# Two modulated transformer layers with quantised weights, routed experts and low-rank adapters

A Trainium2 kernel in raw Bass, and a series of changes to it. Each change is traced through the code, then its result is given.

The kernel keeps X for 1024 tokens in SBUF and runs four normalisations, attention, an expert stage and two MLP passes, with float32r operands held as a rounded part (HH, FH, WRH) and a remainder (HL, FL, WRL). Each normalisation passes from vector statistics to a scalar square root, vector scaling into XN, tensor transposes, scalar rounding into HH and a vector subtraction into HL. Quantised weights arrive as 50 pieces: the sync engine loads CODE and SCALE, the scalar engine makes seven ramps a piece, the vector engine adds them in ACC, and GpSimd multiplies by the scale and splits the result. Matmul jobs take the eight PSUM banks in turn, with s_mm counting finished jobs and s_free counting drained ones. All ordering between engines comes from semaphore counts and from each engine's own program order.

## The inputs

The reference program's inputs, by name, type and shape:

~~~text
L0_attn_x: float32 [2, 512, 512]
L0_attn_wq: float32 [512, 512]
L0_attn_wk: float32 [512, 128]
L0_attn_wv: float32 [512, 128]
L0_attn_wo: float32 [512, 512]
L0_ffn_A_w: float32 [512, 512]
L0_ffn_B_w: float32 [512, 512]
L0_ffn_Wq_w: float32 [16, 512]
L0_ffn_keys: float32 [64, 16]
L0_c: float32 [2, 512]
L0_wmod: float32 [512, 3072]
L1_attn_codes_attn: int32 [4, 512, 512]
L1_attn_scales_attn: float32 [4, 512, 8]
L1_attn_codes_gu: int32 [2, 1792, 512]
L1_attn_scales_gu: float32 [2, 1792, 8]
L1_attn_codes_down: int32 [512, 1792]
L1_attn_scales_down: float32 [512, 28]
L1_attn_lora_A_h: float32 [6, 16, 512]
L1_attn_lora_A_down: float32 [16, 1792]
L1_attn_lora_B_attn: float32 [4, 512, 16]
L1_attn_lora_B_gu: float32 [2, 1792, 16]
L1_attn_lora_B_down: float32 [512, 16]
L1_ffn_gate_q: int32 [1792, 512]
L1_ffn_gate_absmax: float32 [14336]
L1_ffn_up_q: int32 [1792, 512]
L1_ffn_up_absmax: float32 [14336]
L1_ffn_down_q: int32 [512, 1792]
L1_ffn_down_absmax: float32 [14336]
L1_c: float32 [2, 512]
L1_wmod: float32 [512, 3072]
~~~

## The kernel

This version passes the check below. Parts that the changes do not touch are left out, as marked.

~~~python
from contextlib import ExitStack
import numpy as np
import concourse.bass as bass
from concourse import mybir
F32 = mybir.dt.float32
F32R = mybir.dt.float32r
BF16 = mybir.dt.bfloat16
I32 = mybir.dt.int32
ALU = mybir.AluOpType
ACT = mybir.ActivationFunctionType
AX_X = mybir.AxisListType.X
P = 128
B, S, D = 2, 512, 512
T = B * S
NT = T // P
TB = S // P
KC = D // P
HEADS, GROUPS = 32, 8
HD = D // HEADS
REP = HEADS // GROUPS
KVW = GROUPS * HD
EXPERTS, RANK, TOPK = 64, 8, 16
ROUTER = 16
MLP = 1792
MC = MLP // P
LR = 16
EPS = 1e-5
MASKED = -1e30
COLS = [0, 1, 3, 4]
FIRST = [0, 1]
OTHER_ROWS = [(0, j) for j in range(2, 6)] + [(1, j) for j in range(6)]
RAMP = [
# ... lines 33 to 41 left out
PLANES = [7, 1, 2, 3, 4, 5, 6]
PW = 1024
LBW = 256
N_QKV, N_O = 6, 2
GU0, DN0 = 8, 22
GU1, DN1 = 29, 43
PIECES = 50
PIECES_AT = {2: (0, 1), 5: (2,), 7: (3,), 10: (4,), 12: (5,)}
STACKS = 3
RING = 3
AHEAD = 3
HEADS0_AT = [40, 44, 48, 52]
def ramp_at(n):
    if not 0 <= n < B * GROUPS * TB or n % 4 == 3:
        return None
    return divmod(n // 4 * 3 + n % 4, 8)
PROJECTIONS = [key for b in range(B) for key in [("q", b, h) for h in range(REP)] + [("vt", b), ("k", b), ("v", b)]]
def row_after(i):
    return OTHER_ROWS[i:i + 1]
def column_after(i):
    return [row for row in (row_after(i - 1) if i else []) if row[1] in COLS]
# ... lines 63 to 69 left out
    def gates(name):
        for b in range(B):
            jobs.append(((name, b), 0))
    def norm(n):
        for b in range(B):
            for c in range(KC):
                jobs.append((("norm", n, b, c), 1))
# ... lines 77 to 125 left out
def build(nc, a, out):
    jobs = job_list()
    J = {key: n for n, (key, _) in enumerate(jobs)}
    CAST = {}
# ... lines 130 to 132 left out
    with ExitStack() as ctx:
        def sem(name):
            return ctx.enter_context(nc.semaphore(name))
# ... lines 136 to 144 left out
        X = sb("X", [P, NT, D], F32)
        MR = sb("MR", [P, D], F32)
        gab0 = at[0]
        GAB = sb("GAB", [P, B, D], F32)
        MCOL = sb("MCOL", [P, 2, 4, KC, B], F32)
# ... lines 150 to 157 left out
        CT = sb("CT", [P, 2, KC, B], F32)
        ST6 = sb("ST6", [P, NT, 6], F32)
        MV = sb("MV", [P, NT, 2], F32)
        RS = sb("RS", [P, NT], F32)
        SD = sb("SD", [P, NT], F32)
        MX = sb("MX", [P, 2, REP], F32)
        MG = sb("MG", [P, 3, REP], F32)
        HH = sb("HH", [P, KC, T], F32R)
        HL = sb("HL", [P, KC, T], F32R)
        dec0 = at[0]
        CODE = sb("CODE", [P, 2, PW], I32)
        SCALE = sb("SCALE", [P, 2, PW], F32)
        PL = sb("PL", [P, 3, PW], F32)
        ACC = sb("ACC", [P, 2, PW], F32)
        wf0 = at[0]
        WF = sb("WF", [P, 2, PW + LBW], F32)
        R0 = at[0]
        K = 1024
        WM = sb("WM", [P, 3, KC, D], F32, dec0)
        WQKVF = sb("WQKVF", [P, KC, D + 2 * KVW], F32, dec0 + 24 * K)
        WQKVH = sb("WQKVH", [P, KC, D + 2 * KVW], F32R, R0 + 48 * K)
        WQKVL = sb("WQKVL", [P, KC, D + 2 * KVW], F32R, R0 + 60 * K)
        SCT = sb("SCT", [P, 2, KC, 32], F32, wf0)
        MRT = sb("MRT", [P, 2, D], F32, gab0)
        MRG = sb("MRG", [P, 4, D], F32, dec0 + 24 * K)
        GR = sb("GR", [P, D], F32, R0 + 72 * K)
        VT = sb("VT", [P, S], F32, R0 + 74 * K)
        FH = sb("FH", [P, KC, T], F32R, R0)
        FL = sb("FL", [P, KC, T], F32R, R0 + 16 * K)
        KH = sb("KH", [P, T], F32R, R0 + 32 * K)
        KL = sb("KL", [P, T], F32R, R0 + 36 * K)
        V = sb("V", [P, NT, GROUPS, 2, HD], F32, R0 + 40 * K)
        QS = sb("QS", [P, STACKS, REP, S], F32R, R0 + 76 * K)
        KS = sb("KS", [P, STACKS, S], F32R, dec0 + 40 * K)
        PT = sb("PT", [P, 2, TB, REP, P], F32, R0 + 48 * K)
        DG = sb("DG", [P, 2, REP, P], F32R, R0 + 64 * K)
        OT = sb("OT", [P, 2, S], F32, R0 + 68 * K)
        WT = [sb("WT0", [P, PW], F32, R0 + 72 * K), sb("WT1", [P, PW], F32, wf0)]
        NUM = sb("NUM", [P, KC, T], F32, dec0 - 32 * K)
        DEN = sb("DEN", [P, KC, T], F32, dec0 - 16 * K)
        WOF = sb("WOF", [P, KC, D], F32, dec0)
        ATF = sb("ATF", [P, KC, D], F32, dec0 + 8 * K)
        BTF = sb("BTF", [P, KC, D], F32, dec0 + 16 * K)
        WOH = sb("WOH", [P, KC, D], F32R, R0 + 48 * K)
        WOL = sb("WOL", [P, KC, D], F32R, R0 + 56 * K)
        ATH = sb("ATH", [P, KC, D], F32R, R0 + 64 * K)
        ATL = sb("ATL", [P, KC, D], F32R, R0 + 72 * K)
        BTH = sb("BTH", [P, KC, D], F32R, R0 + 80 * K)
        BTL = sb("BTL", [P, KC, D], F32R, R0 + 88 * K)
        RQF = sb("RQF", [P, KC, P], F32, wf0)
        RQH = sb("RQH", [P, KC, P], F32R, wf0 + 2 * K)
        RQL = sb("RQL", [P, KC, P], F32R, wf0 + 4 * K)
        KEYS = sb("KEYS", [ROUTER, EXPERTS], F32, wf0 + 6 * K)
        RQ = sb("RQ", [ROUTER, T], F32, R0)
        SCO = sb("SCO", [P, NT, EXPERTS], F32, R0 + 4 * K)
        SC1 = sb("SC1", [P, NT, EXPERTS], F32, R0 + 6 * K)
        SC2 = sb("SC2", [P, NT, EXPERTS], F32, R0 + 8 * K)
        EX = sb("EX", [P, NT, EXPERTS], F32, R0 + 10 * K)
        T8 = sb("T8", [P, NT, 2, 8], F32, R0 + 12 * K)
        NMX = sb("NMX", [P, NT], F32, R0 + 13 * K)
        SUM = sb("SUM", [P, NT], F32, R0 + 13 * K + 64)
        RSUM = sb("RSUM", [P, NT], F32, R0 + 13 * K + 128)
        GATE = sb("GATE", [P, NT, EXPERTS], F32, R0 + 96 * K)
        WSQ = sb("WSQ", [P, 2, PW], F32, R0 + 32 * K)
        WSO = sb("WSO", [P, 2, PW], F32, R0 + 56 * K)
        WQH = sb("WQH", [P, KC, D], F32R, R0 + 48 * K)
        WQL = sb("WQL", [P, KC, D], F32R, R0 + 56 * K)
        W2H = sb("W2H", [P, KC, D], F32R, R0 + 64 * K)
        W2L = sb("W2L", [P, KC, D], F32R, R0 + 72 * K)
        TL = sb("TL", [P, T], F32R, R0 + 86 * K)
        LF = sb("LF", [P, KC * P + D], F32, wf0)
        LQ = sb("LQ", [P, 2, KC * P + D], F32R, R0 + 32 * K)
        LOA = sb("LOA", [P, 2, KC * P], F32R, R0 + 80 * K)
        LOB = sb("LOB", [P, 2, D], F32R, R0 + 90 * K)
        LGA = sb("LGA", [P, 2, KC * P], F32R, R0 + 94 * K)
        X1T = sb("X1T", [P, S], F32, R0 + 44 * K)
        HID = sb("HID", [P, MC, T], F32, R0)
        WRH = sb("WRH", [P, RING, PW + LBW], F32R, R0 + 56 * K)
        WRL = sb("WRL", [P, RING, PW + LBW], F32R, R0 + 71 * K)
        SG = sb("SG", [P, 2, S], F32, R0 + 90 * K)
        TDH = sb("TDH", [P, T], F32R, R0 + 86 * K)
        TDL = sb("TDL", [P, T], F32R, R0 + 90 * K)
        LDBF = sb("LDBF", [P, D], F32, R0 + 96 * K)
        LDA = sb("LDA", [P, MC, 2 * LR], F32, R0 + 98 * K)
        LDBH = sb("LDBH", [P, D], F32R, R0 + 94 * K)
        LDBL = sb("LDBL", [P, D], F32R, R0 + 96 * K)
        assert R0 + 100 * K <= nc.sbuf_usable_end, (R0, nc.sbuf_usable_end)
        XN = [sb(f"XN{n}", [P, 4, D], F32, R0 + off * K) for n, off in enumerate((40, 40, 40, 0))]
        PS = ctx.enter_context(nc.psum_tensor("PS", [P, 8, 512], F32))
        def bank(key):
            return J[key] % 8
# ... lines 249 to 288 left out
        s_ex = sem("router_exponentials_ready")
        s_code = [sem(f"codes_loaded_{i}") for i in range(2)]
        s_scale = [sem(f"scales_loaded_{i}") for i in range(2)]
        s_plane = sem("ramps_ready")
        s_used = sem("ramps_added")
        s_r0 = sem("first_ramps_ready")
        s_r0g = sem("first_ramps_ready_by_gpsimd")
        s_wf = sem("pieces_scaled")
        s_wh = sem("pieces_rounded")
        s_wl = sem("pieces_split")
        s_lora = [sem(f"lora_loaded_{i}") for i in range(3)]
        s_ldw = sem("lora_down_loaded")
        s_ph = sem("projection_weights_rounded")
# ... lines 302 to 315 left out
        class Chain:
            def __init__(self, eng, s):
                self.eng, self.s, self.n = eng, s, 0
            def __call__(self, ins):
                self.n += 1
                ins.then_inc(self.s, 1)
                self.eng.wait_ge(self.s, self.n)
        block = ctx.enter_context(nc.Block())
        GU_START = {0: GU0, 1: GU1}
        DN_START = {0: DN0, 1: DN1}
        HS_N = {0: 0, 1: MC}
        def slot(p):
            return (p - GU0) % RING
        def ring_no(p):
            return p - GU0 + 1
        def STC(n):
            return n * (TB * (TB + 1) // 2)
        def load_piece(sp, p):
            if p == 0:
                sp.wait_ge(s_mm, J["modrow", 1, 5] + 1)
            if p == N_QKV:
                sp.wait_ge(s_w0l, 1)
                sp.wait_ge(s_w0p, 3)
            if p >= 2:
                sp.wait_ge(s_plane, 7 * (p - 1))
                wait_first_ramp(sp, p - 2)
            sp.dma_start(CODE[:, p % 2], a["CODES"][p]).then_inc(s_code[p % 2], 16)
            if p >= 2:
                sp.wait_ge(s_wf, p - 1)
            for half in range(2):
                sp.dma_start(SCALE[64 * half:64 * half + 64, p % 2],
                             a["SCALES"][p, half:half + 1, :].to_broadcast([64, PW])).then_inc(s_scale[p % 2], 16)
# ... lines 348 to 353 left out
        def scale_loads(p):
            n = sum(2 + (GU0 <= q < DN0) for q in range(p % 2, p + 1, 2))
            return 16 * n
        def o_ramps(t):
            return [divmod(8 * N_QKV + 2 * t + i, 8) for i in range(2)]
        def projection_ramps(i):
            jobs_n = 2 * B * (KC + 1)
            first, last = (8 * AHEAD * x // jobs_n for x in (i, i + 1))
            return [divmod(8 * GU0 + step, 8) for step in range(first, last)]
# ... lines 363 to 386 left out
        def copy_heads(act, n):
            act.wait_ge(s_pv, TB * (n + 1))
            if n >= 2:
                act.wait_ge(s_num[n % 2], 128 * (n // 2))
            nc.scalar.activation(OT[:, n % 2], PS[:, 7], ACT.Copy).then_inc(s_ot, 1)
        def weights_used(eng, p):
            for n in range(2):
                if GU_START[n] <= p < DN_START[n]:
                    eng.wait_ge(s_mm, J["gu", n, p - GU_START[n], B - 1, 1] + 1)
                elif DN_START[n] <= p < DN_START[n] + MC // 2:
                    hidden_used(eng, n, 2 * (p - DN_START[n]) + 1)
        def hidden_used(eng, n, k):
            if k < MC - 1:
                eng.wait_ge(s_hsu, (MC - 1) * n + k + 1)
            else:
                eng.wait_ge(s_mm, J["down", n, NT - 1] + 1)
        def tile_transposed(eng, u):
            g, ti = divmod(u, TB)
            if ti < TB - 1:
                eng.wait_ge(s_xnu, (TB - 1) * g + ti + 1)
            else:
                eng.wait_ge(s_mm, J["norm", g // B, g % B, KC - 1] + 1)
        def ramp_by_gpsimd(p):
            return GU1 + AHEAD <= p < DN1 + AHEAD
        def wait_first_ramp(eng, p):
            same = [q for q in range(p + 1) if ramp_by_gpsimd(q) == ramp_by_gpsimd(p)]
            eng.wait_ge(s_r0g if ramp_by_gpsimd(p) else s_r0, len(same))
        def by_vector(n, k):
            return n == 1 and k % 2 == 0
        def hidden_is_split(eng, n, k):
            if by_vector(n, k):
                eng.wait_ge(s_hsv, k // 2 + 1)
            else:
                eng.wait_ge(s_hsl, MC * n + k + 1 if n == 0 else MC + k // 2 + 1)
        @block.sync
        def _(sp):
            sp.dma_start(CT[:], a["CT"]).then_inc(s_c, 16)
            for l in range(2):
                for j in range(6):
                    n = 6 * l + j
                    if n == len(FIRST):
                        sp.dma_start(WQKVF[:, :, 0:D], a["WQ"].rearrange("(c p) n -> p c n", p=P)).then_inc(s_wqkv, 16)
                    if n >= 3:
                        key = ("modrow", (n - 3) // 6, (n - 3) % 6)
                        sp.wait_ge(s_mm, J[key] + 1)
                    sp.dma_start(WM[:, n % 3], a[f"WM{l}"].rearrange("(c p) n -> p c n", p=P)[:, :, j * D:(j + 1) * D]
                                 ).then_inc(s_wm[n % 3], 16)
            for n in range(B * GROUPS + STACKS):
                if n >= STACKS:
                    move_out(sp, n - STACKS)
                if n < B * GROUPS:
                    load_stack(sp, n)
                for p in PIECES_AT.get(n, ()):
                    load_piece(sp, p)
                if n == B * GROUPS + STACKS - 2:
                    sp.wait_ge(s_wf, N_QKV)
                    sp.dma_start(WOF[:], a["WO"].rearrange("(c p) n -> p c n", p=P)).then_inc(s_wo, 16)
            for dst, name in ((ATF, "AT"), (BTF, "BT")):
                sp.dma_start(dst[:], a[name].rearrange("(c p) n -> p c n", p=P)).then_inc(s_l0w, 16)
            for p in range(N_QKV, PIECES):
                load_piece(sp, p)
            sp.wait_ge(s_out, 16 * NT)
        @block.gpsimd
        def _(pool):
# ... lines 451 to 459 left out
            def scale_piece(p):
                pool.wait_ge(s_used, 7 * (p + 1))
                pool.wait_ge(s_scale[p % 2], scale_loads(p))
                acc, sc = ACC[:, p % 2], SCALE[:, p % 2]
                if p < N_QKV:
                    dst = WT[p] if p < 2 else acc
                    if p < 2:
                        nc.gpsimd.tensor_tensor(dst[:], acc, sc, ALU.mult).then_inc(s_wf, 1)
                    else:
                        link(nc.gpsimd.tensor_tensor(acc, acc, sc, ALU.mult))
                elif p < GU0:
                    if p == N_QKV:
                        pool.wait_ge(s_mm, J["wo", NT - 1] + 1)
                    nc.gpsimd.tensor_tensor(WSO[:, p - N_QKV], acc, sc, ALU.mult).then_inc(s_wf, 1)
                else:
                    if p < GU0 + 2:
                        pool.wait_ge(s_pl, 5)
                    else:
                        pool.wait_ge(s_wl, ring_no(p) - 2)
                    nc.gpsimd.tensor_tensor(WF[:, p % 2, 0:PW], acc, sc, ALU.mult).then_inc(s_wf, 1)
# ... lines 480 to 493 left out
            for n in range(B * GROUPS * TB):
                pool.wait_ge(s_mx, 2 * n + 2)
                link(nc.gpsimd.tensor_scalar(MG[:, 0], MX[:, n % 2], 0.0, 2.0 ** -10, ALU.max, ALU.mult))
                link(nc.gpsimd.tensor_scalar(MG[:, 1], MX[:, n % 2], 1.0 - 2.0 ** -11, 0.0, ALU.mult, ALU.add))
                if n >= 1:
                    pool.wait_ge(s_dg, n)
                link(nc.gpsimd.tensor_tensor(MG[:, 2], MG[:, 0], MG[:, 1], ALU.add))
                if n >= 2:
                    done = STC((n - 2) // TB) + sum(i + 1 for i in range((n - 2) % TB + 1))
                    pool.wait_ge(s_st, done)
                nc.gpsimd.tensor_tensor(DG[:, n % 2], negid[:].unsqueeze(1).to_broadcast([P, REP, P]),
                                        MG[:, 2, :].unsqueeze(2).to_broadcast([P, REP, P]), ALU.mult
# ... lines 506 to 511 left out
            for i, (dst, raw, high) in enumerate(((RQL, RQF, RQH), (ATL, ATF, ATH), (BTL, BTF, BTH))):
                pool.wait_ge(s_w0h, i + 2)
                nc.gpsimd.tensor_tensor(dst[:], raw[:], high[:], ALU.subtract).then_inc(s_w0p, 1)
            for p in range(N_QKV, GU0):
                scale_piece(p)
            pool.wait_ge(s_ph, 1)
            nc.gpsimd.tensor_tensor(W2L[:].rearrange("p c n -> p (c n)"), WSO[:].rearrange("p a n -> p (a n)"),
                                    W2H[:].rearrange("p c n -> p (c n)"), ALU.subtract).then_inc(s_pl, 1)
            pool.wait_ge(s_ph, 2)
            pool.wait_ge(s_pl, 1)
            nc.gpsimd.tensor_tensor(WQL[:].rearrange("p c n -> p (c n)"), WSQ[:].rearrange("p a n -> p (a n)"),
                                    WQH[:].rearrange("p c n -> p (c n)"), ALU.subtract).then_inc(s_pl, 1)
            def split_piece(p):
                w = PW + (LBW if GU0 <= p < DN0 else 0)
                pool.wait_ge(s_wh, ring_no(p))
                nc.gpsimd.tensor_tensor(WRL[:, slot(p), 0:w], WF[:, p % 2, 0:w], WRH[:, slot(p), 0:w], ALU.subtract
                                        ).then_inc(s_wl, 1)
            def first_ramp(p):
                if p >= 2:
                    pool.wait_ge(s_wf, p - 1)
                pool.wait_ge(s_code[p % 2], 16 * (p // 2 + 1))
                nc.gpsimd.tensor_scalar(ACC[:, p % 2], CODE[:, p % 2], RAMP[0][0], RAMP[0][1], ALU.mult, ALU.add
                                        ).then_inc(s_r0g, 1)
            def step(p):
                if ramp_by_gpsimd(p + 1):
                    first_ramp(p + 1)
                if p < PIECES:
                    scale_piece(p)
                if GU0 <= p - 1 < PIECES:
                    split_piece(p - 1)
            def hidden_split(n, k):
                i = HS_N[n] + k
                pool.wait_ge(s_hsh, i + 1)
                nc.gpsimd.tensor_tensor(HL[:, k % 4], HID[:, k], HH[:, k % 4], ALU.subtract).then_inc(s_hsl, 1)
            for p in range(GU0, GU0 + AHEAD):
                step(p)
            for n in range(2):
                for m in range(MC - 1):
                    step(GU_START[n] + m + AHEAD)
                for k in range(2):
                    if not by_vector(n, k):
                        hidden_split(n, k)
                    if k == 0:
                        step(DN_START[n] - 1 + AHEAD)
                for i in range(MC // 2):
                    for k in (2 * i + 2, 2 * i + 3):
                        if k < MC and not by_vector(n, k):
                            hidden_split(n, k)
                    step(DN_START[n] + i + AHEAD)
        @block.scalar
        def _(act):
# ... lines 563 to 566 left out
            for dst, name in ((negid, "NEGID"), (identB, "IDENTB"), (maskB, "MASKB"), (sel, "SEL"), (sumsel, "SUMSEL")):
                act.dma_start(dst[:], a[name]).then_inc(s_const, 16)
            act.dma_start(WQKVF[:, :, D:D + KVW], a["WK"].rearrange("(c p) n -> p c n", p=P)).then_inc(s_wqkv, 16)
            act.dma_start(WQKVF[:, :, D + KVW:], a["WV"].rearrange("(c p) n -> p c n", p=P)).then_inc(s_wqkv, 16)
            act.wait_ge(s_c, 16)
            act.wait_ge(s_sct, 1)
            nc.scalar.activation(SCT[:, :, :, 0:B], CT[:], ACT.Silu).then_inc(s_silu, 1)
            act.wait_ge(s_ident, 16)
            nc.scalar.activation(identR[:], ident[:], ACT.Copy).then_inc(s_silu, 1)
            nc.scalar.activation(onesR[:], ident[:], ACT.Identity, scale=0.0, bias=1.0).then_inc(s_silu, 1)
            def deviations(n, b):
                act.wait_ge(s_var, 2 * n + b + 1)
                tiles = slice(b * TB, (b + 1) * TB)
                nc.scalar.activation(SD[:, tiles], MV[:, tiles, 1], ACT.Sqrt, bias=EPS).then_inc(s_sd, 1)
            def norm_round(n, b):
                layer, v = divmod(n, 2)
                for c in range(KC):
                    if (b, c) == (0, 0):
                        act.wait_ge(s_mc, n + 1)
                    act.wait_ge(s_mm, J["norm", n, b, c] + 1)
                    for dst, done in ((HH[:, c, b * S:(b + 1) * S], s_cast), (XN[n][:, 2 + c % 2], s_whole)):
                        if done is s_whole:
                            act.wait_ge(s_free, J["norm", n, b, c] - 1)
                        nc.scalar.activation(dst, PS[:, bank(("norm", n, b, c))], ACT.Identity,
                                             scale=MCOL[:, layer, 2 * v + 1, c, b:b + 1],
                                             bias=MCOL[:, layer, 2 * v, c, b:b + 1]).then_inc(done, 1)
            def norm(n):
                for b in range(B):
                    deviations(n, b)
                for b in range(B):
                    norm_round(n, b)
            for b in range(B):
                deviations(0, b)
            norm_round(0, 0)
            act.wait_ge(s_wqkv, 48)
            nc.scalar.activation(WQKVH[:], WQKVF[:], ACT.Copy).then_inc(s_wqkvh, 1)
            norm_round(0, 1)
            for b in range(B):
                cols = slice(b * S, (b + 1) * S)
                for h in range(REP):
                    act.wait_ge(s_mm, J["q", b, h] + 1)
                    nc.scalar.activation(FH[:, h, cols], PS[:, bank(("q", b, h))], ACT.Copy).then_inc(s_cast, 1)
                act.wait_ge(s_mm, J["k", b] + 1)
                nc.scalar.activation(KH[:, cols], PS[:, bank(("k", b))], ACT.Copy).then_inc(s_cast, 1)
            def plane(p, i):
                n = 7 * p + i
                if i == 0:
                    act.wait_ge(s_code[p % 2], 16 * (p // 2 + 1))
                if n >= 3:
                    act.wait_ge(s_used, n - 2)
                r = PLANES[i]
                nc.scalar.activation(PL[:, n % 3], CODE[:, p % 2], ACT.Relu, scale=RAMP[r][0], bias=RAMP[r][1]
                                     ).then_inc(s_plane, 1)
            def planes(p):
                for i in range(7):
                    plane(p, i)
# ... lines 623 to 656 left out
            act.wait_ge(s_rqf, 32)
            nc.scalar.activation(RQH[:], RQF[:], ACT.Copy).then_inc(s_w0h, 1)
            act.wait_ge(s_l0w, 32)
            nc.scalar.activation(ATH[:], ATF[:], ACT.Copy).then_inc(s_w0h, 1)
            nc.scalar.activation(BTH[:], BTF[:], ACT.Copy).then_inc(s_w0h, 1)
            norm(1)
            for t in range(NT):
                act.wait_ge(s_nmx, t + 1)
                nc.scalar.activation(EX[:, t], SCO[:, t], ACT.Exp, bias=NMX[:, t:t + 1]).then_inc(s_ex, 1)
            def round_piece(p):
                w = PW + (LBW if GU0 <= p < DN0 else 0)
                act.wait_ge(s_wf, p + 1)
                if GU0 <= p < DN0:
                    act.wait_ge(s_scale[p % 2], scale_loads(p))
# ... lines 671 to 673 left out
                else:
                    weights_used(act, p - RING)
                nc.scalar.activation(WRH[:, slot(p), 0:w], WF[:, p % 2, 0:w], ACT.Copy).then_inc(s_wh, 1)
            for t in range(NT):
                act.wait_ge(s_mm, J["zt", t] + 1)
                nc.scalar.activation(FH[:, :, t * P:(t + 1) * P],
                                     PS[:, bank(("zt", t))].rearrange("p (c k) -> p c k", c=KC), ACT.Copy
                                     ).then_inc(s_cast, 1)
                for p, i in o_ramps(t):
                    if i > 0:
                        plane(p, i - 1)
                if t == NT - 2:
                    deviations(2, 0)
            deviations(2, 1)
            act.wait_ge(s_mm, J["z", NT - 1] + 1)
            act.wait_ge(s_wf, GU0)
            nc.scalar.activation(W2H[:].rearrange("p c n -> p (c n)"), WSO[:].rearrange("p a n -> p (a n)"),
                                 ACT.Copy).then_inc(s_ph, 1)
            nc.scalar.activation(WQH[:].rearrange("p c n -> p (c n)"), WSQ[:].rearrange("p a n -> p (a n)"),
                                 ACT.Copy).then_inc(s_ph, 1)
            act.dma_start(LF[:], a["LQKV"]).then_inc(s_lora[0], 16)
            for b in range(B):
                norm_round(2, b)
            act.wait_ge(s_pl, 2)
            act.wait_ge(s_lora[0], 16)
            nc.scalar.activation(LQ[:, 0], LF[:], ACT.Copy).then_inc(s_ph, 1)
            act.wait_ge(s_pl, 3)
            act.dma_start(LF[:], a["LO"]).then_inc(s_lora[1], 16)
            act.wait_ge(s_lora[1], 16)
            nc.scalar.activation(LOA[:, 0], LF[:, 0:KC * P], ACT.Copy).then_inc(ch_act, 1)
            nc.scalar.activation(LOB[:, 0], LF[:, KC * P:], ACT.Copy).then_inc(s_ph, 1)
            act.wait_ge(s_pl, 4)
            act.dma_start(LF[:, 0:KC * P], a["LGA"]).then_inc(s_lora[2], 16)
            act.wait_ge(s_lora[2], 16)
            nc.scalar.activation(LGA[:, 0], LF[:, 0:KC * P], ACT.Copy).then_inc(s_ph, 1)
            def round_inner(key):
                act.wait_ge(s_mm, J[key] + 1)
                nc.scalar.activation(TL[:, key[1] * S:(key[1] + 1) * S], PS[:, bank(key)], ACT.Copy).then_inc(s_cast, 1)
            def ride(i):
                for p, step in projection_ramps(i):
                    if step > 0:
                        plane(p, step - 1)
# ... lines 716 to 732 left out
            def step(p):
                if GU0 + AHEAD <= p < PIECES:
                    planes(p)
                if GU0 <= p - 1 < PIECES:
                    round_piece(p - 1)
# ... lines 738 to 784 left out
        def _(dve):
# ... lines 786 to 793 left out
            def mod_column(l, j):
                v = COLS.index(j)
                dve.wait_ge(s_mm, J["modcol", l, j] + 1)
                nc.vector.reduce_sum(MCOL[:, l, v],
                                     PS[:, bank(("modcol", l, j))].rearrange("p (c k m) -> p c m k", k=KC, m=32)
                                     [:, :, 0:B, :], AX_X).then_inc(s_free, 1)
                if v % 2:
                    dve.wait_ge(s_free, J["modcol", l, j] + 1)
                    nc.vector.tensor_scalar(MCOL[:, l, v], MCOL[:, l, v], 1.0, None, ALU.add).then_inc(s_mc, 1)
# ... lines 803 to 808 left out
            def stats(t):
                link(nc.vector.bn_stats(ST6[:, t], X[:, t]))
                ins = nc.vector.bn_aggr(MV[:, t], ST6[:, t])
                if t % TB == TB - 1:
                    ins.then_inc(s_var, 1)
                else:
                    link(ins)
            def normalise(n, b):
                dve.wait_ge(s_sd, B * n + b + 1)
                link(nc.vector.reciprocal(RS[:, b * TB:(b + 1) * TB], SD[:, b * TB:(b + 1) * TB]))
                for ti in range(TB):
                    t = b * TB + ti
                    u = (B * n + b) * TB + ti
                    if u % (B * TB) >= 2:
                        tile_transposed(dve, u - 2)
                    nc.vector.tensor_scalar(XN[n][:, u % 2], X[:, t], MV[:, t, 0:1], RS[:, t:t + 1],
                                            ALU.subtract, ALU.mult).then_inc(s_xn, 1)
            def modulate(n, b):
                for c in range(KC):
                    key = ("norm", n, b, c)
                    cols = slice(b * S, (b + 1) * S)
                    dve.wait_ge(s_cast, CAST[key])
                    dve.wait_ge(s_whole, (B * n + b) * KC + c + 1)
                    nc.vector.tensor_tensor(HL[:, c, cols], XN[n][:, 2 + c % 2], HH[:, c, cols], ALU.subtract
                                            ).then_inc(s_free, 1)
            def rest(dst, key, high, scale=None, rows=slice(0, P)):
                dve.wait_ge(s_mm, J[key] + 1)
                dve.wait_ge(s_cast, CAST[key])
                src = PS[rows, bank(key)]
                if scale is None:
                    ins = nc.vector.tensor_tensor(dst, src, high, ALU.subtract)
                else:
                    ins = nc.vector.scalar_tensor_tensor(dst, src, scale, high, ALU.mult, ALU.subtract)
                ins.then_inc(s_free, 1)
            def gates(name):
                for b in range(B):
                    dve.wait_ge(s_mm, J[name, b] + 1)
                    nc.vector.tensor_copy(GAB[:, b], PS[:, bank((name, b))]).then_inc(s_free, 1)
                dve.wait_ge(s_free, J[name, B - 1] + 1)
            def residual(key, t):
                dve.wait_ge(s_mm, J[key] + 1)
                link(nc.vector.tensor_tensor(PS[:, bank(key)], PS[:, bank(key)], GAB[:, t // TB], ALU.mult))
                nc.vector.tensor_tensor(X[:, t], X[:, t], PS[:, bank(key)], ALU.add).then_inc(s_free, 1)
                dve.wait_ge(s_free, J[key] + 1)
            def ramp(p, i):
                acc = ACC[:, p % 2]
                if i == 0:
                    if ramp_by_gpsimd(p):
                        return
                    dve.wait_ge(s_code[p % 2], 16 * (p // 2 + 1))
                    if p >= 2:
                        dve.wait_ge(s_wf, p - 1)
                    nc.vector.tensor_scalar(acc, CODE[:, p % 2], RAMP[0][0], RAMP[0][1], ALU.mult, ALU.add
                                            ).then_inc(s_r0, 1)
                    return
                n, r = 7 * p + i - 1, PLANES[i - 1]
                dve.wait_ge(s_plane, n + 1)
                if i == 1:
                    wait_first_ramp(dve, p)
                    ins = nc.vector.scalar_tensor_tensor(acc, acc, RAMP[0][2], PL[:, n % 3], ALU.min, ALU.add)
                else:
                    dve.wait_ge(s_used, n)
                    ins = nc.vector.scalar_tensor_tensor(acc, PL[:, n % 3], RAMP[r][2], acc, ALU.min, ALU.add)
                ins.then_inc(s_used, 1)
            def hidden_split(n, k):
                dve.wait_ge(s_hsh, HS_N[n] + k + 1)
                nc.vector.tensor_tensor(HL[:, k % 4], HID[:, k], HH[:, k % 4], ALU.subtract).then_inc(s_hsv, 1)
            def decode(p):
                for i in range(8):
                    ramp(p, i)
            def divide(b, h):
# ... lines 880 to 882 left out
                link(nc.vector.reciprocal(DEN[:, h, cols], DEN[:, h, cols]))
                nc.vector.tensor_tensor(NUM[:, h, cols], NUM[:, h, cols], DEN[:, h, cols], ALU.mult).then_inc(s_div, 1)
            def split_heads(b, h):
                cols = slice(b * S, (b + 1) * S)
                dve.wait_ge(s_oh, b * REP + h + 1)
                nc.vector.tensor_tensor(FL[:, h, cols], NUM[:, h, cols], FH[:, h, cols], ALU.subtract).then_inc(s_oL, 1)
            for b in range(B):
                dve.wait_ge(s_x[b], 16)
                for ti in range(TB):
                    stats(b * TB + ti)
                if b == 0:
                    for j in FIRST:
                        mod_row(0, j)
                    for j in FIRST:
                        mod_column(0, j)
                normalise(0, b)
            modulate(0, 0)
            dve.wait_ge(s_wqkvh, 1)
            nc.vector.tensor_tensor(WQKVL[:], WQKVF[:], WQKVH[:], ALU.subtract).then_inc(s_wqkvl, 1)
            modulate(0, 1)
            for i, key in enumerate(PROJECTIONS):
                b = key[1]
                cols = slice(b * S, (b + 1) * S)
                if key[0] == "q":
                    rest(FL[:, key[2], cols], key, FH[:, key[2], cols])
                elif key[0] == "k":
# ... lines 909 to 944 left out
            dve.wait_ge(s_w0h, 1)
            nc.vector.tensor_tensor(WOL[:], WOF[:], WOH[:], ALU.subtract).then_inc(s_w0l, 1)
            for h in range(REP):
                divide(1, h)
# ... lines 949 to 951 left out
            gates("ga0")
            for b in range(B):
                for ti in range(TB):
                    t = b * TB + ti
                    residual(("wo", t), t)
                    stats(t)
                normalise(1, b)
            for b in range(B):
                modulate(1, b)
            for b in range(B):
                dve.wait_ge(s_mm, J["rq", b] + 1)
                nc.vector.tensor_copy(RQ[:, b * S:(b + 1) * S], PS[0:ROUTER, bank(("rq", b))]).then_inc(s_free, 1)
            for b in range(B):
                dve.wait_ge(s_mm, J["score", b] + 1)
                nc.vector.tensor_copy(SCO[:, b * TB:(b + 1) * TB].rearrange("p t e -> p (t e)"),
                                      PS[:, bank(("score", b)), 0:TB * EXPERTS]).then_inc(s_free, 1)
            dve.wait_ge(s_free, J["score", B - 1] + 1)
            for t in range(NT):
                link(nc.vector.max(T8[:, t, 0], SCO[:, t]))
                nc.vector.tensor_scalar(NMX[:, t:t + 1], T8[:, t, 0, 0:1], -1.0, None, ALU.mult).then_inc(s_nmx, 1)
                link(nc.vector.match_replace(SC1[:, t], T8[:, t, 0], SCO[:, t], -3e38))
                link(nc.vector.max(T8[:, t, 1], SC1[:, t]))
# ... lines 974 to 982 left out
            for i in range(NT + 2):
# ... lines 984 to 991 left out
                if 1 <= i <= NT:
# ... lines 993 to 996 left out
                    nc.vector.tensor_tensor(FL[:, :, cols], PS[:, bank(("zt", t))].rearrange("p (c k) -> p c k", c=KC),
                                            FH[:, :, cols], ALU.subtract).then_inc(s_free, 1)
                if i >= 2:
                    t = i - 2
                    residual(("y", t), t)
                    stats(t)
                if 1 <= i <= NT:
                    for p, step in o_ramps(i - 1):
                        ramp(p, step)
            for b in range(B):
                normalise(2, b)
            for b in range(B):
                modulate(2, b)
            dve.wait_ge(s_ph, 3)
            nc.vector.tensor_tensor(LQ[:, 1], LF[:], LQ[:, 0], ALU.subtract).then_inc(s_pl, 1)
            dve.wait_ge(s_ph, 4)
            dve.wait_ge(ch_act, 1)
            link(nc.vector.tensor_tensor(LOA[:, 1], LF[:, 0:KC * P], LOA[:, 0], ALU.subtract))
            nc.vector.tensor_tensor(LOB[:, 1], LF[:, KC * P:], LOB[:, 0], ALU.subtract).then_inc(s_pl, 1)
            dve.wait_ge(s_ph, 5)
            nc.vector.tensor_tensor(LGA[:, 1], LF[:, 0:KC * P], LGA[:, 0], ALU.subtract).then_inc(s_pl, 1)
            def inner(key):
                cols = slice(key[1] * S, (key[1] + 1) * S)
                rest(TL[64:P, cols], key, TL[64:P, cols], rows=slice(64, P))
            def ride(i):
                for p, step in projection_ramps(i):
                    ramp(p, step)
# ... lines 1024 to 1030 left out
            for b in range(B):
                inner(("to", b))
                ride((B + b) * (KC + 1))
                for m in range(KC):
                    key, cols = ("o", b, m), slice(b * S, (b + 1) * S)
                    dve.wait_ge(s_mm, J[key] + 1)
                    link(nc.vector.tensor_tensor(X1T[:], PS[:, bank(key)], HH[:, m, cols], ALU.add))
                    nc.vector.tensor_tensor(X1T[:], X1T[:], HL[:, m, cols], ALU.add).then_inc(s_x1, 1)
                    dve.wait_ge(s_cast, CAST[key])
                    nc.vector.tensor_tensor(HL[:, m, cols], X1T[:], HH[:, m, cols], ALU.subtract).then_inc(s_free, 1)
                    dve.wait_ge(s_free, J[key] + 1)
                    ride((B + b) * (KC + 1) + m + 1)
            for b in range(B):
                inner(("tgu", b))
            for n in range(2):
                for m in range(MC):
                    decode(GU_START[n] + m + AHEAD)
                    for b in range(B):
# ... lines 1049 to 1051 left out
                        nc.vector.tensor_tensor(HID[:, m, b * S:(b + 1) * S], SG[:, i % 2],
                                                PS[:, bank(("gu", n, m, b, 1))], ALU.mult).then_inc(s_free, 2)
                if n == 0:
                    dve.wait_ge(s_ldh, 1)
                    nc.vector.tensor_tensor(LDBL[:], LDBF[:], LDBH[:], ALU.subtract).then_inc(s_ldl, 1)
                    for b in range(B):
                        cols = slice(b * S, (b + 1) * S)
                        rest(TDL[:, cols], ("td", b), TDH[:, cols])
                gates(f"g{n}")
                if n == 1:
                    hidden_split(n, 0)
                for i in range(MC // 2):
                    if DN_START[n] + i + AHEAD < PIECES:
                        decode(DN_START[n] + i + AHEAD)
                    if n == 1 and 2 * i + 2 < MC:
                        hidden_split(n, 2 * i + 2)
                for b in range(B):
                    for ti in range(TB):
                        t = b * TB + ti
                        residual(("down", n, t), t)
                        if n == 0:
                            stats(t)
                    if n == 0:
                        normalise(3, b)
                if n == 0:
                    for b in range(B):
                        modulate(3, b)
        @block.tensor
        def _(pe):
            def begin(key):
                if J[key] >= 8:
                    pe.wait_ge(s_free, J[key] - 7)
                return PS[:, bank(key)]
# ... lines 1085 to 1091 left out
            def h_cols(cols):
                return lambda k: (HH[:, k, cols], HL[:, k, cols])
            def f_cols(cols):
                return lambda k: (FH[:, k, cols], FL[:, k, cols])
            def pair(hi, lo, cols):
                return lambda k: (hi[:, k, cols], lo[:, k, cols])
# ... lines 1098 to 1108 left out
            def mod_column(l, j):
                dst = begin(("modcol", l, j))
                pe.wait_ge(s_free, J["modrow", l, j] + 1)
                for c in range(KC):
                    ins = nc.tensor.transpose(dst[:, c * P:(c + 1) * P],
                                              MRT[:, COLS.index(j) % 2, c * P:(c + 1) * P], ident[:])
                ins.then_inc(s_mm, 1)
            def norm(n):
                for b in range(B):
                    dst = [begin(("norm", n, b, c)) for c in range(KC)]
                    for ti in range(TB):
                        u = (B * n + b) * TB + ti
                        pe.wait_ge(s_xn, u + 1)
                        for c in range(KC):
                            ins = nc.tensor.transpose(dst[c][:, ti * P:(ti + 1) * P],
                                                      XN[n][:, u % 2, c * P:(c + 1) * P], ident[:])
                            if ti == TB - 1:
                                ins.then_inc(s_mm, 1)
                        if ti < TB - 1:
                            ins.then_inc(s_xnu, 1)
            def gates(name, l, w):
                pe.wait_ge(s_mr, 1)
                for b in range(B):
                    dst = begin((name, b))
                    q = 64 * l + 32 * w
                    nc.tensor.matmul(dst, sel[q:q + B, b], MR[q:q + B], start=True, stop=True).then_inc(s_mm, 1)
# ... lines 1135 to 1268 left out
            def outer(dst, weights, b):
                nc.tensor.matmul(dst, weights[0], TL[:, b * S:(b + 1) * S], start=False, stop=False)
                return nc.tensor.matmul(dst, weights[1], TL[:, b * S:(b + 1) * S], start=False, stop=True)
# ... lines 1272 to 1302 left out
                            def w(k):
                                off = (mat * KC + k) * P
                                return WRH[:, slot(p), off:off + P], WRL[:, slot(p), off:off + P]
# ... lines 1306 to 1361 left out
    def f(name):
        return np.asarray(x[name])
# ... lines 1364 to 1383 left out
    def attn(codes):
        return codes.reshape(D, 2, 2, P).transpose(1, 3, 2, 0).reshape(2, P, PW)
    def attn_s(s):
        return s.reshape(D, 2, 2, 2).transpose(1, 3, 2, 0).reshape(2, 2, PW)
    def gu(g, u):
        return np.stack([g, u]).reshape(2, MC, P, KC, P).transpose(1, 4, 0, 3, 2).reshape(MC, P, PW)
    def gu_s(g, u):
        return np.stack([g, u]).reshape(2, MC, P, KC, 2).transpose(1, 4, 0, 3, 2).reshape(MC, 2, PW)
    def down(w):
        return w.reshape(D, MC // 2, 2, P).transpose(1, 3, 2, 0).reshape(MC // 2, P, PW)
    def down_s(s):
        return s.reshape(D, MC // 2, 2, 2).transpose(1, 3, 2, 0).reshape(MC // 2, 2, PW)
# ... lines 1396 to 1436 left out
def kernel(**inputs):
# ... lines 1438 to 1441 left out
    a = {k: nc.dram_tensor(f"in_{k}", v.shape, mybir.dt.from_np(v.dtype), kind="ExternalInput").ap()
         for k, v in arrays.items()}
    out = nc.dram_tensor("out_x", (T, D), F32, kind="ExternalOutput").ap()
# ... lines 1445 to 1448 left out
~~~

## The check

Each version is built for the chip and then run in the instruction-level simulator with its race detector on. The run must end, and the outputs must be finite and agree with the reference within bounds. A version can fail by a data race (a PSUM bank conflict among them), a semaphore race, a deadlock, NaN or inf, wrong values, a read of memory that it has not written, or a refusal by the build. The simulator fills memory that was never written with NaN and refuses most reads of bytes that still belong to an earlier tile.

## Change 1, to the kernel above

~~~diff
--- before.py
+++ after.py
@@ -682,9 +682,6 @@
                 for p, i in o_ramps(t):
                     if i > 0:
                         plane(p, i - 1)
-                if t == NT - 2:
-                    deviations(2, 0)
-            deviations(2, 1)
             act.wait_ge(s_mm, J["z", NT - 1] + 1)
             act.wait_ge(s_wf, GU0)
             nc.scalar.activation(W2H[:].rearrange("p c n -> p (c n)"), WSO[:].rearrange("p a n -> p (a n)"),
@@ -692,8 +689,7 @@
             nc.scalar.activation(WQH[:].rearrange("p c n -> p (c n)"), WSQ[:].rearrange("p a n -> p (a n)"),
                                  ACT.Copy).then_inc(s_ph, 1)
             act.dma_start(LF[:], a["LQKV"]).then_inc(s_lora[0], 16)
-            for b in range(B):
-                norm_round(2, b)
+            norm(2)
             act.wait_ge(s_pl, 2)
             act.wait_ge(s_lora[0], 16)
             nc.scalar.activation(LQ[:, 0], LF[:], ACT.Copy).then_inc(s_ph, 1)
~~~

The change moves both deviations(2, b) calls on the scalar engine from inside and right after the zt loop to after the W2H and WQH casts, where norm(2) now issues them ahead of both norm_round calls. Two things are to be checked: whether everything the scalar engine waits for before deviations(2, 0) completes without normalise(2, 0), and whether s_sd still reaches each count normalise awaits only after the matching SD columns are written.

After the `zt` loop the scalar engine waits for `J["z", NT - 1] + 1` on s_mm and for s_wf to reach `GU0` = 8. The last two counts of s_wf are pieces 6 and 7. `o_ramps(t)` covers steps 48 to 63, eight a piece, and the vector engine adds them at i = 1 to 8, so `ramp(7, 7)` brings s_used to the 56 that `scale_piece(7)` awaits. The z and zt jobs lead to the y residuals, which the same vector loop finishes with tile 7 at i = 9. `normalise(2, 0)` stands after that loop, so neither wait needs it. s_var 5 and 6 come from `stats(3)` and `stats(7)`, also inside it.

Each `deviations` call adds one to s_sd on the Sqrt that writes its four SD columns. Call (2, 0) still makes 5 and call (2, 1) still makes 6, which are the values `B * n + b + 1` that `normalise` awaits. `norm(2)` issues both before `norm_round(2, 0)`, so the vector engine passes both `normalise` calls and reaches `modulate(2, 0)`, whose s_free counts the rounding awaits from c = 2.

Verdict: it passes the check.

Result: the version passed the check.

## Change 2, on top of change 1

This one passes the check and is taken as given; a later change starts from it.

~~~diff
--- before.py
+++ after.py
@@ -292,7 +292,6 @@
         s_plane = sem("ramps_ready")
         s_used = sem("ramps_added")
         s_r0 = sem("first_ramps_ready")
-        s_r0g = sem("first_ramps_ready_by_gpsimd")
         s_wf = sem("pieces_scaled")
         s_wh = sem("pieces_rounded")
         s_wl = sem("pieces_split")
@@ -338,7 +337,7 @@
                 sp.wait_ge(s_w0p, 3)
             if p >= 2:
                 sp.wait_ge(s_plane, 7 * (p - 1))
-                wait_first_ramp(sp, p - 2)
+                sp.wait_ge(s_r0, p - 1)
             sp.dma_start(CODE[:, p % 2], a["CODES"][p]).then_inc(s_code[p % 2], 16)
             if p >= 2:
                 sp.wait_ge(s_wf, p - 1)
@@ -406,13 +405,8 @@
                 eng.wait_ge(s_xnu, (TB - 1) * g + ti + 1)
             else:
                 eng.wait_ge(s_mm, J["norm", g // B, g % B, KC - 1] + 1)
-        def ramp_by_gpsimd(p):
-            return GU1 + AHEAD <= p < DN1 + AHEAD
-        def wait_first_ramp(eng, p):
-            same = [q for q in range(p + 1) if ramp_by_gpsimd(q) == ramp_by_gpsimd(p)]
-            eng.wait_ge(s_r0g if ramp_by_gpsimd(p) else s_r0, len(same))
         def by_vector(n, k):
-            return n == 1 and k % 2 == 0
+            return n == 1 and k % 2 == 1
         def hidden_is_split(eng, n, k):
             if by_vector(n, k):
                 eng.wait_ge(s_hsv, k // 2 + 1)
@@ -526,15 +520,7 @@
                 pool.wait_ge(s_wh, ring_no(p))
                 nc.gpsimd.tensor_tensor(WRL[:, slot(p), 0:w], WF[:, p % 2, 0:w], WRH[:, slot(p), 0:w], ALU.subtract
                                         ).then_inc(s_wl, 1)
-            def first_ramp(p):
-                if p >= 2:
-                    pool.wait_ge(s_wf, p - 1)
-                pool.wait_ge(s_code[p % 2], 16 * (p // 2 + 1))
-                nc.gpsimd.tensor_scalar(ACC[:, p % 2], CODE[:, p % 2], RAMP[0][0], RAMP[0][1], ALU.mult, ALU.add
-                                        ).then_inc(s_r0g, 1)
             def step(p):
-                if ramp_by_gpsimd(p + 1):
-                    first_ramp(p + 1)
                 if p < PIECES:
                     scale_piece(p)
                 if GU0 <= p - 1 < PIECES:
@@ -574,6 +560,8 @@
             act.wait_ge(s_ident, 16)
             nc.scalar.activation(identR[:], ident[:], ACT.Copy).then_inc(s_silu, 1)
             nc.scalar.activation(onesR[:], ident[:], ACT.Identity, scale=0.0, bias=1.0).then_inc(s_silu, 1)
+            act.wait_ge(s_wqkv, 48)
+            nc.scalar.activation(WQKVH[:], WQKVF[:], ACT.Copy).then_inc(s_wqkvh, 1)
             def deviations(n, b):
                 act.wait_ge(s_var, 2 * n + b + 1)
                 tiles = slice(b * TB, (b + 1) * TB)
@@ -593,14 +581,8 @@
             def norm(n):
                 for b in range(B):
                     deviations(n, b)
-                for b in range(B):
                     norm_round(n, b)
-            for b in range(B):
-                deviations(0, b)
-            norm_round(0, 0)
-            act.wait_ge(s_wqkv, 48)
-            nc.scalar.activation(WQKVH[:], WQKVF[:], ACT.Copy).then_inc(s_wqkvh, 1)
-            norm_round(0, 1)
+            norm(0)
             for b in range(B):
                 cols = slice(b * S, (b + 1) * S)
                 for h in range(REP):
@@ -849,8 +831,6 @@
             def ramp(p, i):
                 acc = ACC[:, p % 2]
                 if i == 0:
-                    if ramp_by_gpsimd(p):
-                        return
                     dve.wait_ge(s_code[p % 2], 16 * (p // 2 + 1))
                     if p >= 2:
                         dve.wait_ge(s_wf, p - 1)
@@ -860,7 +840,7 @@
                 n, r = 7 * p + i - 1, PLANES[i - 1]
                 dve.wait_ge(s_plane, n + 1)
                 if i == 1:
-                    wait_first_ramp(dve, p)
+                    dve.wait_ge(s_r0, p + 1)
                     ins = nc.vector.scalar_tensor_tensor(acc, acc, RAMP[0][2], PL[:, n % 3], ALU.min, ALU.add)
                 else:
                     dve.wait_ge(s_used, n)
@@ -892,10 +872,10 @@
                     for j in FIRST:
                         mod_column(0, j)
                 normalise(0, b)
-            modulate(0, 0)
-            dve.wait_ge(s_wqkvh, 1)
-            nc.vector.tensor_tensor(WQKVL[:], WQKVF[:], WQKVH[:], ALU.subtract).then_inc(s_wqkvl, 1)
-            modulate(0, 1)
+                modulate(0, b)
+                if b == 0:
+                    dve.wait_ge(s_wqkvh, 1)
+                    nc.vector.tensor_tensor(WQKVL[:], WQKVF[:], WQKVH[:], ALU.subtract).then_inc(s_wqkvl, 1)
             for i, key in enumerate(PROJECTIONS):
                 b = key[1]
                 cols = slice(b * S, (b + 1) * S)
@@ -951,9 +931,10 @@
                     t = b * TB + ti
                     residual(("wo", t), t)
                     stats(t)
+                if b:
+                    modulate(1, b - 1)
                 normalise(1, b)
-            for b in range(B):
-                modulate(1, b)
+            modulate(1, B - 1)
             for b in range(B):
                 dve.wait_ge(s_mm, J["rq", b] + 1)
                 nc.vector.tensor_copy(RQ[:, b * S:(b + 1) * S], PS[0:ROUTER, bank(("rq", b))]).then_inc(s_free, 1)
@@ -1001,7 +982,6 @@
                         ramp(p, step)
             for b in range(B):
                 normalise(2, b)
-            for b in range(B):
                 modulate(2, b)
             dve.wait_ge(s_ph, 3)
             nc.vector.tensor_tensor(LQ[:, 1], LF[:], LQ[:, 0], ALU.subtract).then_inc(s_pl, 1)
@@ -1055,12 +1035,12 @@
                         rest(TDL[:, cols], ("td", b), TDH[:, cols])
                 gates(f"g{n}")
                 if n == 1:
-                    hidden_split(n, 0)
+                    hidden_split(n, 1)
                 for i in range(MC // 2):
                     if DN_START[n] + i + AHEAD < PIECES:
                         decode(DN_START[n] + i + AHEAD)
-                    if n == 1 and 2 * i + 2 < MC:
-                        hidden_split(n, 2 * i + 2)
+                    if n == 1 and 2 * i + 3 < MC:
+                        hidden_split(n, 2 * i + 3)
                 for b in range(B):
                     for ti in range(TB):
                         t = b * TB + ti
@@ -1068,10 +1048,11 @@
                         if n == 0:
                             stats(t)
                     if n == 0:
+                        if b:
+                            modulate(3, b - 1)
                         normalise(3, b)
                 if n == 0:
-                    for b in range(B):
-                        modulate(3, b)
+                    modulate(3, B - 1)
         @block.tensor
         def _(pe):
             def begin(key):
~~~

## Change 3, to the kernel above

~~~diff
--- before.py
+++ after.py
@@ -292,7 +292,6 @@
         s_plane = sem("ramps_ready")
         s_used = sem("ramps_added")
         s_r0 = sem("first_ramps_ready")
-        s_r0g = sem("first_ramps_ready_by_gpsimd")
         s_wf = sem("pieces_scaled")
         s_wh = sem("pieces_rounded")
         s_wl = sem("pieces_split")
@@ -338,7 +337,7 @@
                 sp.wait_ge(s_w0p, 3)
             if p >= 2:
                 sp.wait_ge(s_plane, 7 * (p - 1))
-                wait_first_ramp(sp, p - 2)
+                sp.wait_ge(s_r0, p - 1)
             sp.dma_start(CODE[:, p % 2], a["CODES"][p]).then_inc(s_code[p % 2], 16)
             if p >= 2:
                 sp.wait_ge(s_wf, p - 1)
@@ -408,9 +407,6 @@
                 eng.wait_ge(s_mm, J["norm", g // B, g % B, KC - 1] + 1)
         def ramp_by_gpsimd(p):
             return GU1 + AHEAD <= p < DN1 + AHEAD
-        def wait_first_ramp(eng, p):
-            same = [q for q in range(p + 1) if ramp_by_gpsimd(q) == ramp_by_gpsimd(p)]
-            eng.wait_ge(s_r0g if ramp_by_gpsimd(p) else s_r0, len(same))
         def by_vector(n, k):
             return n == 1 and k % 2 == 0
         def hidden_is_split(eng, n, k):
@@ -531,7 +527,7 @@
                     pool.wait_ge(s_wf, p - 1)
                 pool.wait_ge(s_code[p % 2], 16 * (p // 2 + 1))
                 nc.gpsimd.tensor_scalar(ACC[:, p % 2], CODE[:, p % 2], RAMP[0][0], RAMP[0][1], ALU.mult, ALU.add
-                                        ).then_inc(s_r0g, 1)
+                                        ).then_inc(s_r0, 1)
             def step(p):
                 if ramp_by_gpsimd(p + 1):
                     first_ramp(p + 1)
@@ -864,7 +860,7 @@
                 n, r = 7 * p + i - 1, PLANES[i - 1]
                 dve.wait_ge(s_plane, n + 1)
                 if i == 1:
-                    wait_first_ramp(dve, p)
+                    dve.wait_ge(s_r0, p + 1)
                     ins = nc.vector.scalar_tensor_tensor(acc, acc, RAMP[0][2], PL[:, n % 3], ALU.min, ALU.add)
                 else:
                     dve.wait_ge(s_used, n)
~~~

The change removes s_r0g and wait_first_ramp, so that first ramps from both the vector engine and GpSimd increment s_r0, which readers await by piece number. Two things are to be checked: whether s_r0 reaching p + 1 implies that piece p's own first ramp is in ACC where the producing engine switches, and whether s_r0 reaching p - 1 implies that CODE[:, p % 2] is free to reload.

The vector engine produces first ramps for pieces 0 to 31 and 46 to 49, and GpSimd for pieces 32 to 45. Piece 31's second ramp now awaits s_r0 >= 32, meant to follow `ramp(31, 0)`. GpSimd calls `first_ramp(32)` at the start of `step(31)`, before `scale_piece(31)`. That call awaits s_wf >= 31, which is piece 30 scaled, and the codes of piece 32. Loading those codes awaits s_plane 217 and s_r0 31, both of which concern pieces up to 30. Nothing makes `first_ramp(32)` follow `ramp(31, 0)` or the wait after it.

With s_r0 at 31, either engine's increment can therefore make 32. If GpSimd's comes first, the vector wait for piece 31 passes while `ramp(31, 0)` may still be writing `ACC[:, 1]`. The Trainium skill's VectorE page says its pipeline drain does not make a same-engine read after write safe, so this wait matters on a chip too. The count does not name its producer, and that is a semaphore race.

Taken alone, the reload's count would have the same ambiguity: `load_piece(33)` awaits s_r0 >= 32, which does not by itself name piece 31's ramp. Its earlier wait for s_plane 224, which needs s_used 221 and so `ramp(31, 4)`, is what keeps `CODE[:, 1]` safe.

Verdict: it fails with a semaphore race.

Result: the version failed with a semaphore race.

~~~text
SemaphoreRace: Pool (I-1661) increments semaphore 153:first_ramps_ready from 32 to 33 and is not ordered after DVE (I-5685)'s wait for it >= 32, which can be met by DVE (I-5682) (incremented it to 32) and also by this update: on hardware the wait may pass after either.
~~~

## Change 4, on top of change 2

~~~diff
--- before.py
+++ after.py
@@ -532,13 +532,11 @@
             for p in range(GU0, GU0 + AHEAD):
                 step(p)
             for n in range(2):
-                for m in range(MC - 1):
+                for m in range(MC):
                     step(GU_START[n] + m + AHEAD)
                 for k in range(2):
                     if not by_vector(n, k):
                         hidden_split(n, k)
-                    if k == 0:
-                        step(DN_START[n] - 1 + AHEAD)
                 for i in range(MC // 2):
                     for k in (2 * i + 2, 2 * i + 3):
                         if k < MC and not by_vector(n, k):
~~~

The change moves GpSimd's step(DN_START[n] - 1 + AHEAD) from after the k = 0 position of the hidden splits into the preceding loop over m. Two things are to be checked: whether the s_used, s_wl and s_wh counts that this step awaits can arrive before hidden_split(n, 0) is issued, and whether each piece is still scaled and split once, in the order s_wf and s_wl count.

The moved call is `step(24)` for n = 0 and `step(45)` for n = 1. `scale_piece(24)` awaits s_used 175, which the vector engine reaches in `decode(24)` at m = 13, before it forms `HID[:, 13]`. It also awaits s_wl 15, the split of piece 22, which GpSimd issued in `step(23)`. `split_piece(23)` awaits s_wh 16. The scalar `step(24)` rounds piece 23 right after `planes(24)`, and the ring wait there is for the gu job at m = 12. `hidden_split(0, 0)` raises only s_hsl, which `hidden_is_split` reads for the down product, after the gu jobs. So none of these counts needs it. For n = 1 the values are s_used 322, s_wl 36 and s_wh 37, with the gu job at m = 12 again.

Steps 8, 9 and 10 come first. The loops then give 11 to 24, 25 to 31, 32 to 45 and 46 to 52. `p < PIECES` stops scaling at 49, and `step(50)` splits piece 49. Every piece from 8 is scaled and split once in ascending order, so the s_wf and s_wl counts keep their meaning. Only the order of a step and `hidden_split(n, 0)` on GpSimd differs.

Verdict: it passes the check.

Result: the version passed the check.

## Change 5, to the kernel above

~~~diff
--- before.py
+++ after.py
@@ -864,7 +864,7 @@
                 n, r = 7 * p + i - 1, PLANES[i - 1]
                 dve.wait_ge(s_plane, n + 1)
                 if i == 1:
-                    wait_first_ramp(dve, p)
+                    dve.wait_ge(s_r0, p + 1)
                     ins = nc.vector.scalar_tensor_tensor(acc, acc, RAMP[0][2], PL[:, n % 3], ALU.min, ALU.add)
                 else:
                     dve.wait_ge(s_used, n)
~~~

The change makes the vector engine wait for s_r0 to reach p + 1 before the second ramp of every piece, instead of calling wait_first_ramp. Two things are to be checked: whether s_r0 can reach p + 1 for every piece, including those for which ramp_by_gpsimd holds, and whether that wait orders the read of ACC[:, p % 2] after the first ramp by whichever engine wrote it.

s_r0 is raised by the vector engine in `ramp(p, 0)`, after the early return for pieces where `ramp_by_gpsimd` holds. Those are pieces 32 to 45, for which GpSimd's `first_ramp` raises s_r0g. Pieces 0 to 31 bring s_r0 to 32, and the next vector first ramp is that of piece 46.

In `decode(32)`, at n = 1 and m = 0, `ramp(32, 0)` returns at once. `ramp(32, 1)` then awaits s_r0 >= 33 while the counter stands at 32. The 33rd increment belongs to `ramp(46, 0)`, issued in the down loop after decodes 32 to 45, behind this wait on the same in-order queue. The vector engine waits for an instruction of its own. s_used stays at 224, so scalar `plane(32, 3)`, which awaits 225, stops, and `scale_piece(32)` never sees 231.

The ordering place fails with it. GpSimd writes `ACC[:, p % 2]` for these pieces and reports on s_r0g, which the new line does not read. A count of s_r0 up to 32 says nothing about that write. The deadlock at piece 32 comes before any such read.

Verdict: it deadlocks.

Result: the version deadlocked.

~~~text
DeadlockException: Deadlock detected!
simulate(): machine quiescent with 10 timeline(s) still parked — deadlock:
  Core 0: DVE waits for an instruction of its own.
  Core 0: DVE is stuck at I-5820 (TensorScalarPtr, kernel.py:868): first_ramps_ready (Sem153) is 32 and must be >= 33. DVE I-6205 (TensorScalarPtr, kernel.py:861) would add 1, but comes 256 instructions after this wait, on the same engine; 3 more instructions would add to it.
  Core 0: PE is stuck at I-11200 (EventSemaphore, just before kernel.py:1088): pieces_split (Sem157) is 23 and must be >= 24. PL I-1676 (TensorTensor, kernel.py:527) would add 1, but comes 2 instructions after I-1673, where PL is stuck; 18 more instructions would add to it.
[cut]
~~~

## Change 6, to the kernel above

~~~diff
--- before.py
+++ after.py
@@ -338,7 +338,7 @@
                 sp.wait_ge(s_w0p, 3)
             if p >= 2:
                 sp.wait_ge(s_plane, 7 * (p - 1))
-                wait_first_ramp(sp, p - 2)
+                sp.wait_ge(s_r0, p - 1)
             sp.dma_start(CODE[:, p % 2], a["CODES"][p]).then_inc(s_code[p % 2], 16)
             if p >= 2:
                 sp.wait_ge(s_wf, p - 1)
~~~

The change makes load_piece wait for s_r0 to reach p - 1 before reloading CODE[:, p % 2], instead of calling wait_first_ramp for piece p - 2. Two things are to be checked: whether s_r0 can reach p - 1 for every piece loaded, given which engine increments it, and whether the waits before the load still cover every reader of the previous codes in that CODE slot, GpSimd included.

s_r0 counts the first ramps of the vector engine alone: pieces 0 to 31, then 46 to 49. GpSimd reports pieces 32 to 45 on s_r0g. `load_piece(33)` awaits s_r0 >= 32 and passes, but `load_piece(34)` awaits 33. The 33rd increment comes from `ramp(46, 0)` in the down loop of n = 1.

Before that, the vector engine must run `decode(34)`. There `ramp(34, 1)` has n = 238 and awaits s_plane >= 239, raised by `plane(34, 0)` on the scalar engine. That plane awaits `s_code[0]` at 16 * 18 = 288, and the increment from 272 to 288 belongs to `load_piece(34)`. The sync engine waits for the vector engine, which waits for the scalar engine, which waits for the sync engine. GpSimd's `first_ramp(34)` awaits the same 288.

The slot's readers are still covered. Piece 34 replaces the codes of piece 32, and s_plane 231 includes `plane(32, 6)`, which awaited s_used 228. That lies beyond `ramp(32, 1)`, which awaited s_r0g for GpSimd's read. No codes are overwritten too soon; the load of piece 34 is simply never issued.

Verdict: it deadlocks.

Result: the version deadlocked.

~~~text
DeadlockException: Deadlock detected!
simulate(): machine quiescent with 6 timeline(s) still parked — deadlock:
  Core 0: DVE waits for ACT, ACT waits for SP, SP waits for DVE.
  Core 0: DVE is stuck at I-5873 (EventSemaphore, just before kernel.py:868): ramps_ready (Sem151) is 238 and must be >= 239. ACT I-3316 (Activation, kernel.py:618) would add 1, but comes 1 instruction after I-3315, where ACT is stuck; 111 more instructions would add to it.
  Core 0: ACT is stuck at I-3315 (EventSemaphore, just before kernel.py:618): codes_loaded_0 (Sem147) is 272 and must be >= 288. SP I-697 (DMACopy, kernel.py:342) would add 16, but SP is stuck at it; 7 more instructions would add to it.
[cut]
~~~
